# A change to a kernel

A Trainium2 kernel in Tile for eight cores. Each change is traced through the code before it is run; then its result is given, and at the end why.

## The inputs

From the reference program:

~~~python
kernel_name = 'mk_adj_preln_d4_adj_r2_f5057c'
~~~

The reference program's inputs, by name, type and shape, before any split over the cores:

~~~text
x: bfloat16 [4096, 128]
adj: bfloat16 [4096, 4096]
L0_gnn_W: bfloat16 [128, 256]
L0_gnn_b: bfloat16 [128]
L1_gnn_W: bfloat16 [128, 128]
L1_gnn_b: bfloat16 [128]
L2_gnn_W_msg: bfloat16 [128, 128]
L2_gnn_b_msg: bfloat16 [128]
L2_gnn_W_ih: bfloat16 [384, 128]
L2_gnn_W_hh: bfloat16 [384, 128]
L2_gnn_b_ih: bfloat16 [384]
L2_gnn_b_hh: bfloat16 [384]
L3_gnn_W1: bfloat16 [128, 128]
L3_gnn_b1: bfloat16 [128]
L3_gnn_W2: bfloat16 [128, 128]
L3_gnn_b2: bfloat16 [128]
~~~

## The kernel

This version passes the check below. Parts that the changes do not touch are left out, as marked.

~~~python
from contextlib import ExitStack, nullcontext
import concourse.bass as bass
from concourse import mybir
from concourse.masks import make_identity
F32 = mybir.dt.float32
BF16 = mybir.dt.bfloat16
FP16 = mybir.dt.float16
U16 = mybir.dt.uint16
U32 = mybir.dt.uint32
ALU = mybir.AluOpType
ACT = mybir.ActivationFunctionType
AX = mybir.AxisListType
GROUPS = [list(range(8))]
KEY_SHIFT = 2.0**-10
SQ_SCALE = 64.0
def input_shard_spec():
    rows = (("core_a", "core_b", "hbm"), None)
    return {"x": rows, "adj": rows}
def kernel(tc, ins, outs):
    nc = tc.nc
    out = outs[0]
    P = 128
    V, S, G, T = nc.vector, nc.scalar, nc.gpsimd, nc.tensor
    order = ExitStack()
    E = mybir.EngineType
    def manual(*engines):
        order.close()
        order.enter_context(tc.manual_schedule(engines=set(engines)))
    SYNC = mybir.DependencyInfo(mybir.DependencyClass.Sync, mybir.DependencyReason.DATA)
    with ExitStack() as es:
        es.enter_context(order)
        manual(E.PE)
        keep = es.enter_context(tc.sbuf_pool(name="keep", bufs=1))
        work = es.enter_context(tc.sbuf_pool(name="work", bufs=2))
        tiny = es.enter_context(tc.sbuf_pool(name="tiny", bufs=6))
        dram = es.enter_context(tc.tile_pool(name="dram", bufs=1, space=bass.MemoryType.DRAM))
        nat_es = ExitStack()
        nat = nat_es.enter_context(tc.sbuf_pool(name="nat", bufs=1, reuse_waits="tile"))
        x_bf = keep.tile([P, 4, P], BF16, name="x_bf")
        nc.sync.dma_start(out=x_bf[:], in_=ins["x"].rearrange("(p c) d -> p c d", c=4))
        adj_nat = [nat.tile([P, 4, 512], BF16, name=f"adj_nat{r}") for r in range(8)]
        adj_v = ins["adj"].rearrange("(p c) j -> p c j", c=4)
        def load(name, shape, src, eng=nc.sync):
            t = keep.tile(shape, BF16, name=name)
            eng.dma_start(out=t[:], in_=src)
            return t
        row = lambda n: ins[n].rearrange("(o d) -> o d", o=1)
        col = lambda n: ins[n].rearrange("(d o) -> d o", o=1)
        def load_adj(r, cs=slice(0, 4)):
            return nc.sync.dma_start(out=adj_nat[r][:, cs, :], in_=adj_v[:, cs, r * 512 : (r + 1) * 512])
# ... lines 51 to 54 left out
        ones = keep.tile([P, P], BF16, name="ones")
        V.memset(ones[:], 1.0)
        eps5 = keep.tile([P, 1], F32, name="eps5")
        V.memset(eps5[:], 1e-5)
        eps10 = keep.tile([P, 1], F32, name="eps10")
        V.memset(eps10[:], 1e-10)
        scr = keep.tile([P, 2], F32, name="scr")
        S.activation(out=scr[:, :1], in_=eps5[:], func=ACT.Abs_reciprocal_sqrt)
        mhp = keep.tile([P, 4], F32, name="mhp")
        V.memset(mhp[:], -0.5)
        ident = keep.tile([P, P], BF16, name="ident")
        make_identity(nc, ident[:])
        c32 = keep.tile([P, P], FP16, name="c32")
        V.memset(c32[:], 0.0)
        V.memset(c32[:32, :], SQ_SCALE / 32)
        V.memset(c32[32:33, :], SQ_SCALE)
        c32e = keep.tile([96, P], FP16, name="c32e")
# ... lines 72 to 74 left out
        mhalf = keep.tile([P, 33], F32, name="mhalf")
        V.memset(mhalf[:], -0.5 / SQ_SCALE)
        brow = keep.tile([2, 512], BF16, name="brow")
        V.memset(brow[:], 0.0)
        adjT = [keep.tile([P, 4, 512], BF16, name=f"adjT{r}") for r in range(8)]
        def rsqrt_act(dst, v, bias=0.0):
            S.activation(out=dst, in_=v, func=ACT.Abs_reciprocal_sqrt, bias=bias)
        def layer_norm(x, dst, extra=None, pool=False):
            n = len(x)
            st = tiny.tile([P, 4, 6], F32, name="st")
            mv = tiny.tile([P, 4, 2], F32, name="mv")
# ... lines 86 to 88 left out
            rs = tiny.tile([P, 4], F32, name="rs")
            if pool:
                ve = tiny.tile([P, 4], F32, name="ve")
# ... lines 92 to 95 left out
            xm = work.tile([P, 4, P], F32, name="xm", tag="xm")
# ... lines 97 to 105 left out
        def ln_stats(x):
            n = len(x)
            st = tiny.tile([P, 4, 6], F32, name="st")
            mv = tiny.tile([P, 4, 2], F32, name="mv")
# ... lines 110 to 113 left out
            rs = tiny.tile([P, 4], F32, name="rs")
            rsqrt_act(rs[:, :n], mv[:, :n, 1], eps5[:])
            xm = work.tile([P, 4, P], F32, name="xm", tag="xm")
# ... lines 117 to 119 left out
        def ln_out(stats, dst, extra=None):
            rs, xm = stats
            for c in range(len(dst)):
                if extra is None:
                    last = V.tensor_scalar(out=dst[c], in0=xm[:, c, :], scalar1=rs[:, c : c + 1], scalar2=None, op0=ALU.mult)
                else:
                    last = V.tensor_scalar(out=dst[c], in0=xm[:, c, :], scalar1=rs[:, c : c + 1], scalar2=extra[:, c : c + 1], op0=ALU.mult, op1=ALU.mult)
            return last
        h0 = keep.tile([P, 4, P], BF16, name="h0")
        h0_last, _ = layer_norm([x_bf[:, c, :] for c in range(4)], [h0[:, c, :] for c in range(4)])
        h_all0 = nat.tile([P, 8, 4, P], BF16, name="h_all0")
# ... lines 131 to 133 left out
        def after_h0(d):
            tc.add_manual_dep(d.ins, h0_last.ins.name, SYNC, reason="h0 first")
# ... lines 136 to 153 left out
        keys = [keep.tile([P, 4, 1024], F32, name=f"key{i}") for i in range(2)]
# ... lines 155 to 158 left out
        X_all = keep.tile([P, 4, 8, P], FP16, name="X_all")
        G.memset(X_all[:], 0.0)
        shifts = keep.tile([P, 7], U32, name="shifts")
        G.iota(shifts[:], [[1, 7]], base=5, channel_multiplier=0, allow_small_or_imprecise_dtypes=True)
        prow = keep.tile([P, 4], U32, name="prow")
        G.iota(prow[:], [[0, 4]], base=0, channel_multiplier=32, allow_small_or_imprecise_dtypes=True)
        bitm = keep.tile([P, 7], U32, name="bitm")
        G.memset(bitm[:], 1)
        m05 = keep.tile([P, 1], F32, name="m05")
        G.memset(m05[:], -0.5)
        m6 = keep.tile([P, 1], F32, name="m6")
        V.memset(m6[:], -6.0)
        codes0 = keep.tile([P, 4, 28], BF16, name="codes0")
        V.memset(codes0[:], 0.0)
        def bit_codes(dst, src):
            b = tiny.tile([P, 4, 7], U32, name="bits", bufs=2)
            V.tensor_tensor(out=b[:], in0=src.unsqueeze(2).to_broadcast([P, 4, 7]), in1=shifts[:].unsqueeze(1).to_broadcast([P, 4, 7]), op=ALU.logical_shift_right)
            V.tensor_scalar(out=b[:], in0=b[:], scalar1=1, scalar2=None, op0=ALU.bitwise_and)
            V.tensor_scalar(out=dst, in0=b[:], scalar1=2.0, scalar2=-1.0, op0=ALU.mult, op1=ALU.add)
        code32 = keep.tile([P, 32], F32, name="code32")
        G.iota(code32[:], [[1, 32]], base=0, channel_multiplier=0, allow_small_or_imprecise_dtypes=True)
        def agg_mm(ps, h, src, r, t, start, stop):
            T.matmul(ps[:], lhsT=src, rhs=adjT[r][:, t, h * 256 : (h + 1) * 256], start=start, stop=stop)
        def evac_T(ps, name):
            sb = work.tile([P, 256], BF16, name=name)
            S.copy(out=sb[:], in_=ps[:, :256])
            return sb
        waits = {}
        def send_half(cc, h, hall, src):
            with tc.issue_after(waits[id(cc)].ins) if h else nullcontext():
                incs = []
                for c in (2 * h, 2 * h + 1):
                    incs.append(cc.remote_dma_broadcast_einops(hall[:, c], src[:, c, :], remote_sem=cc.sems[c], repeat="R p d -> S p R d"))
                for c in (2 * h, 2 * h + 1):
                    waits[id(cc)] = cc.wait_inc(cc.sems[c], incs[c % 2], acquire=[hall[:, c]])
        def gathered(name, pool=keep):
            return pool.tile([P, 4, 8, P], BF16, name=name)
        x1 = keep.tile([P, 4, P], F32, name="x1")
        g1 = keep.tile([P, 4, P], BF16, name="g1")
        hA1 = gathered("hA1")
        rsum = keep.tile([P, 4], F32, name="rsum")
        dinv = keep.tile([P, 4], F32, name="dinv")
        dd = keep.tile([P, 4], F32, name="dd")
        sqrs = keep.tile([P, 4], F32, name="sqrs")
        top2 = keep.tile([P, 4, 32], F32, name="top2")
        wgT = keep.tile([P, 768], BF16, name="wgT")
        one1 = keep.tile([P, 1], F32, name="one1")
        V.memset(one1[:], 1.0)
        with tc.psum_pool(name="psF", bufs=1, reuse_waits="tile") as psF:
            aggs = [psF.tile([P, 256], F32, name=f"agg{h}") for h in range(2)]
            rp = psF.tile([P, 4], F32, name="rp")
            h0T = keep.tile([P, 512], BF16, name="h0T")
            w0T = keep.tile([P, 256], BF16, name="w0T")
            def transF(dst, srcs):
                pt = psF.tile([P, 512], BF16, name="ptw", tag="o", bufs=2)
                for i, s in enumerate(srcs):
                    T.transpose(pt[:, i * P : (i + 1) * P], s, ident[:])
                V.tensor_copy(out=dst, in_=pt[:, : len(srcs) * P])
            def TR(r):
                for tt in range(2):
                    pt = psF.tile([P, 2, 512], BF16, name="ptb", tag="ptb", bufs=3)
                    for t in range(2):
                        for c in range(4):
                            T.transpose(pt[:, t, c * P : (c + 1) * P], adj_nat[r][:, c, 2 * tt + t : 2 * tt + t + 4 * 127 + 1 : 4], ident[:])
                    (V.tensor_copy if tt == 0 else S.copy)(out=adjT[r][:, 2 * tt : 2 * tt + 2, :], in_=pt[:])
            def TR_half(r, h):
                for tt in range(2):
                    pt = psF.tile([P, 2, 256], BF16, name="pth", tag="ptb", bufs=3)
                    for t in range(2):
                        for i in range(2):
                            tq = 2 * tt + t
                            T.transpose(pt[:, t, i * P : (i + 1) * P], adj_nat[r][:, 2 * h + i, tq : tq + 4 * 127 + 1 : 4], ident[:])
                    (V.tensor_copy if tt == 0 else S.copy)(out=adjT[r][:, 2 * tt : 2 * tt + 2, h * 256 : (h + 1) * 256], in_=pt[:])
            def AG(r, hs=(0, 1)):
                for h in hs:
                    for t in range(4):
                        agg_mm(aggs[h], h, h_all0[:, r, t, :], r, t, r == 0 and t == 0, r == 7 and t == 3)
            def RS(r):
                for t in range(4):
                    for c in range(4):
                        T.matmul(rp[:, c : c + 1], lhsT=adjT[r][:, t, c * P : (c + 1) * P], rhs=ones[:, :1],
                                 start=(r == 0 and t == 0 and c == 0), stop=(r == 7 and t == 3), skip_group_check=True)
            os_ = []
            def o_pre(h):
                o = psF.tile([P, 2, P], F32, name="o", tag="o", bufs=2)
                T.matmul(o[:], lhsT=ones[:1, :], rhs=b0r[:].unsqueeze(1).to_broadcast([1, 2, P]), start=True, stop=True)
                for i in range(2):
                    c = 2 * h + i
                    T.matmul(o[:, i, :], lhsT=h0T[:, c * P : (c + 1) * P], rhs=w0T[:, :P], start=False, stop=False, skip_group_check=True)
                os_.append(o)
            aTs = [None, None]
            def o_fin(h):
                for i in range(2):
                    T.matmul(os_[h][:, i, :], lhsT=aTs[h][:, i * P : (i + 1) * P], rhs=w0T[:, P:], start=False, stop=True, skip_group_check=True)
            for i in range(24):
                pt = psF.tile([P, 512], F32, name="ptx", tag="ptb", bufs=3) if i % 8 == 0 else pt
# ... lines 255 to 275 left out
            def upd0(h):
                hs = slice(2 * h, 2 * h + 2)
                V.scalar_tensor_tensor(out=x1[:, hs, :], in0=os_[h][:], scalar=0.0, in1=x_bf[:, hs, :], op0=ALU.max, op1=ALU.add)
            with tc.collective(replica_groups=GROUPS, shared_outs=[hA1[:, c] for c in range(4)], sems=4) as cc:
# ... lines 280 to 286 left out
                ptg = psF.tile([P, 1024], BF16, name="ptg", tag="ptb", bufs=3)
                for i, t in enumerate([wih[:, g, :] for g in range(3)] + [whh[:, g, :] for g in range(3)]):
                    T.transpose(ptg[:, i * P : (i + 1) * P], t, ident[:])
                S.copy(out=wgT[:], in_=ptg[:, :768])
                ln = ln_stats([x1[:, 2 + i, :] for i in range(2)])
# ... lines 292 to 295 left out
        with tc.psum_pool(name="psum", bufs=2, reuse_waits="tile") as psum:
            def trans(dst, srcs, eng=V):
                pt = psum.tile([P, 1024], BF16, name="pt", tag="o")
                for i, s in enumerate(srcs):
                    T.transpose(pt[:, i * P : (i + 1) * P], s, ident[:])
                (V.tensor_copy if eng is V else S.copy)(out=dst, in_=pt[:, : len(srcs) * P])
            def aggregate(h_all, extra=None, hooks={}, post_jA=None, post_jAB=None):
                ps = [psum.tile([P, 256], F32, name=f"agg{h}", tag="agg") for h in range(2)]
# ... lines 304 to 320 left out
            def keep_warm(n, tag="o"):
                ws = psum.tile([P, 512], F32, name="ws", tag=tag)
                for i in range(n):
                    T.matmul(ws[:], lhsT=ident[:], rhs=adjT[i % 8][:, 0, :], start=True, stop=True)
            w1mT = keep.tile([P, 256], BF16, name="w1mT")
            def bcast_row(name, rw):
                pb = psum.tile([P, P], F32, name="pb", tag="o")
                T.matmul(pb[:], lhsT=ones[:1, :], rhs=rw, start=True, stop=True)
                t = keep.tile([P, P], F32, name=name)
                S.copy(out=t[:], in_=pb[:])
                return t
# ... lines 332 to 335 left out
            bmc = keep.tile([P, 1], F32, name="bmc")
            b31c = keep.tile([P, 1], F32, name="b31c")
            ctab = keep.tile([28, 4, P], BF16, name="ctab")
            def side_work():
                with tc.issue_after(l0_last.ins):
                    cnat = tiny.tile([P, 4, 7], BF16, name="cnat", bufs=1)
                    bit_codes(cnat[:], prow[:])
                    V.tensor_tensor(out=bitm[:], in0=bitm[:], in1=shifts[:], op=ALU.logical_shift_left)
                    for k in range(4):
                        V.tensor_copy(out=codes0[:, k, 7 * k : 7 * k + 7], in_=cnat[:, k, :])
                    V.tensor_copy(out=bmc[:], in_=bmc_bf[:])
                    V.tensor_copy(out=b31c[:], in_=b31c_bf[:])
            def side_work2():
                ptc = psum.tile([28, 4, P], BF16, name="ptc", tag="o")
                for k in range(4):
                    T.transpose(ptc[:, k, :], codes0[:, k, :], ident[:])
                S.copy(out=ctab[:], in_=ptc[:])
            def own_rows(ps, h):
                for i in range(2):
                    T.matmul(ps[:, i * P : (i + 1) * P], lhsT=g1[:, 2 * h + i, :], rhs=ident[:], start=False, stop=True, skip_group_check=True)
            aTl = {}
            o1 = {}
            def evacA(ps):
                aTl[0] = evac_T(ps[0], "aT")
            def dense1(h):
                o = psum.tile([P, 2, P], F32, name="o")
                for i in range(2):
                    T.matmul(o[:, i, :], lhsT=aTl[h][:, i * P : (i + 1) * P], rhs=w1mT[:, :P], start=True, stop=True)
                o1[h] = o
            agg1 = aggregate(hA1, own_rows, hooks={0: evacA, 4: lambda ps: dense1(0)}, post_jA=side_work)
            h2T = keep.tile([P, 512], BF16, name="h2T")
            def h2_trans(h):
                trans(h2T[:, h * 256 : (h + 1) * 256], [h2[:, 2 * h + i, :] for i in range(2)])
            x2 = keep.tile([P, 4, P], F32, name="x2")
            h2 = keep.tile([P, 4, P], BF16, name="h2")
            hA2 = gathered("hA2")
            hhs, sss = {}, {}
            def norm1_a(h):
                hh = work.tile([P, 2, P], F32, name="hh")
                for i in range(2):
                    c = 2 * h + i
                    V.scalar_tensor_tensor(out=hh[:, i, :], in0=o1[h][:, i, :], scalar=dinv[:, c : c + 1], in1=b1b[:], op0=ALU.mult, op1=ALU.add)
                hhs[h] = hh
            def norm1_b(h):
                sqs = work.tile([P, P], F32, name="sqs")
                ss = tiny.tile([P, 2], F32, name="ss")
                for i in range(2):
                    S.activation(out=sqs[:], in_=hhs[h][:, i, :], func=ACT.Square, accum_out=ss[:, i : i + 1])
                ssc = tiny.tile([P, 2], F32, name="ssc")
                V.tensor_scalar_max(out=ssc[:], in0=ss[:], scalar1=1e-24)
                rn = tiny.tile([P, 2], F32, name="rn")
                rsqrt_act(rn[:], ssc[:])
                for i in range(2):
                    c = 2 * h + i
                    V.scalar_tensor_tensor(out=x2[:, c, :], in0=hhs[h][:, i, :], scalar=rn[:, i : i + 1], in1=x1[:, c, :], op0=ALU.mult, op1=ALU.add)
# ... lines 391 to 408 left out
            def gate_pre(h):
                grz = psum.tile([P, 2, 2, P], F32, name="grz", tag="grz")
                gn = psum.tile([P, 2, 2, P], F32, name="gn", tag="gn")
# ... lines 412 to 415 left out
                for i in range(2):
                    c = 2 * h + i
                    lhsT = h2T[:, c * P : (c + 1) * P]
                    T.matmul(grz[:, :, i, :], lhsT=lhsT, rhs=wgT[:, 384:640], start=False, stop=False, skip_group_check=True)
                    T.matmul(gn[:, 1, i, :], lhsT=lhsT, rhs=wgT[:, 640:768], start=False, stop=False, skip_group_check=True)
                gates.append((grz, gn))
            dbc = keep.tile([P, 512], F32, name="dbc")
            def dbc_mm():
                for h in range(2):
                    dbp = psum.tile([P, 256], F32, name="dbp", tag="o")
                    for i in range(2):
                        dg, dgl = dgs[2 * h + i]
                        T.matmul(dbp[:, i * P : (i + 1) * P], lhsT=ones[:], rhs=dg[:], start=True, stop=False)
                        T.matmul(dbp[:, i * P : (i + 1) * P], lhsT=ones[:], rhs=dgl[:], start=False, stop=True)
                    S.copy(out=dbc[:, h * 256 : (h + 1) * 256], in_=dbp[:])
            msg = {}
            def msg_mm(h):
                mT = psum.tile([P, 256], F32, name="mT", tag="o")
                T.matmul(mT[:], lhsT=w1mT[:, P:], rhs=aTl[h][:], start=True, stop=True)
                msgT = work.tile([P, 256], BF16, name="msgT")
                S.activation(out=msgT[:], in_=mT[:], func=ACT.Relu, bias=bmc[:])
                msg[h] = msgT
            def gate_mm(h):
                grz, gn = gates[h]
                for i in range(2):
                    T.matmul(grz[:, :, i, :], lhsT=msg[h][:, i * P : (i + 1) * P], rhs=wgT[:, 0:256], start=False, stop=True, skip_group_check=True)
                for i in range(2):
                    T.matmul(gn[:, 0, i, :], lhsT=msg[h][:, i * P : (i + 1) * P], rhs=wgT[:, 256:384], start=False, stop=True, skip_group_check=True)
            gate_pre(0)
            rg, zg, zn, nn, u1 = {}, {}, {}, {}, {}
            def gru_gates(h):
                grz = gates[h][0]
                rg[h] = work.tile([P, 2, P], F32, name="rg")
                S.activation(out=rg[h][:], in_=grz[:, 0], func=ACT.Sigmoid)
                zg[h] = work.tile([P, 2, P], F32, name="zg")
                S.activation(out=zg[h][:], in_=grz[:, 1], func=ACT.Sigmoid)
                zn[h] = work.tile([P, 2, P], F32, name="zn")
                S.activation(out=zn[h][:], in_=grz[:, 1], func=ACT.Sigmoid, scale=-1.0)
                nn[h] = work.tile([P, 2, P], F32, name="nn")
                u1[h] = work.tile([P, 2, P], F32, name="u1")
            def gru_t(h):
                V.tensor_tensor(out=rg[h][:], in0=rg[h][:], in1=gates[h][1][:, 1], op=ALU.mult)
            def gru_t2(h):
                V.tensor_tensor(out=rg[h][:], in0=rg[h][:], in1=gates[h][1][:, 0], op=ALU.add)
            def gru_n(h):
                return S.activation(out=nn[h][:], in_=rg[h][:], func=ACT.Tanh)
            def gru_u(h, eng):
                hs = slice(2 * h, 2 * h + 2)
                eng.tensor_tensor(out=u1[h][:], in0=zg[h][:], in1=h2[:, hs, :], op=ALU.mult)
                eng.tensor_tensor(out=u1[h][:], in0=u1[h][:], in1=x2[:, hs, :], op=ALU.add)
            def gru_x(h):
                hs = slice(2 * h, 2 * h + 2)
                V.tensor_mul(out=nn[h][:], in0=nn[h][:], in1=zn[h][:])
                V.tensor_add(out=x3[:, hs, :], in0=nn[h][:], in1=u1[h][:])
            stats = {}
            def ln3_stats(h):
                st = tiny.tile([P, 4, 6], F32, name="st")
                mv = tiny.tile([P, 4, 2], F32, name="mv")
# ... lines 474 to 477 left out
                rs = tiny.tile([P, 4], F32, name="rs")
                ve = tiny.tile([P, 4], F32, name="ve")
                V.tensor_scalar_add(out=ve[:, :2], in0=mv[:, :2, 1], scalar1=1e-5)
                G.tensor_tensor(out=rs[:, :2], in0=ve[:, :2], in1=mhp[:, :2], op=ALU.pow)
                xm = work.tile([P, 4, P], F32, name="xm", tag="xm")
# ... lines 483 to 485 left out
            def ln3_out(h):
                rs, xm = stats[h]
                for i in range(2):
                    c = 2 * h + i
                    last = V.tensor_scalar(out=g3[:, c, :], in0=xm[:, i, :], scalar1=rs[:, i : i + 1], scalar2=dd[:, c : c + 1], op0=ALU.mult, op1=ALU.mult)
                return last
            x3 = keep.tile([P, 4, P], F32, name="x3")
            g3 = keep.tile([P, 4, P], BF16, name="g3")
            hA3 = gathered("hA3")
            def gates_A(ps):
                gate_mm(0)
                gru_gates(0)
                gate_pre(1)
            def between():
                h2_trans(1)
                side_work2()
# ... lines 502 to 504 left out
            for c in range(4):
                dgf = work.tile([P, P], F32, name="dgf")
                V.tensor_scalar_mul(out=dgf[:], in0=ident[:], scalar1=dd[:, c : c + 1])
                dg = keep.tile([P, P], BF16, name=f"dg{c}")
                V.tensor_copy(out=dg[:], in_=dgf[:])
                dgl = keep.tile([P, P], BF16, name=f"dgl{c}")
                V.tensor_sub(out=dgl[:], in0=dgf[:], in1=dg[:])
                dgs.append((dg, dgl))
            with tc.collective(replica_groups=GROUPS, shared_outs=[hA3[:, c] for c in range(4)], sems=4) as cc:
# ... lines 514 to 517 left out
                aTl[1] = work.tile([P, 256], BF16, name="aT")
# ... lines 519 to 539 left out
            tab = dram.tile([4096, P], BF16, name="tab")
            tab_v = tab[:].rearrange("(p c r) d -> p c r d", p=P, c=4)
            for h, dep in ((0, g3_last), (1, w3)):
                d = nc.sync.dma_start(out=tab_v[:, 2 * h : 2 * h + 2], in_=hA3[:, 2 * h : 2 * h + 2])
                tc.add_manual_dep(d.ins, dep.ins.name, SYNC, reason="behind the second half's exchange")
            zT = keep.tile([P, 2, 256], BF16, name="zT")
            X = keep.tile([33, 2, 256], FP16, name="X")
            nsq = keep.tile([P, 4], F32, name="nsq")
            z_all = gathered("z_all")
            zsqs, zf, xrs, sps = {}, {}, {}, {}
            def z_evac(ps, h):
                aT = work.tile([P, 256], BF16, name="aT")
                V.tensor_tensor(out=aT[:], in0=ps[h][:], in1=dbc[:, h * 256 : (h + 1) * 256], op=ALU.mult)
                aTl[h] = aT
            def z_mm(h):
                zp = psum.tile([P, 256], F32, name="zp", tag="o")
                T.matmul(zp[:], lhsT=w31[:], rhs=aTl[h][:], start=True, stop=True)
                zf[h] = work.tile([P, 256], F32, name="zf")
                S.activation(out=zf[h][:], in_=zp[:], func=ACT.Identity, bias=b31c[:])
            def z_out(h):
                V.scalar_tensor_tensor(out=zT[:, h, :], in0=zf[h][:], scalar=0.1, in1=zf[h][:], op0=ALU.mult, op1=ALU.max)
                zsq = work.tile([P, 256], F32, name="zsq")
                S.activation(out=zsq[:], in_=zT[:, h, :], func=ACT.Square)
                zsqs[h] = zsq
            def own_z(c):
                return zT[:].rearrange("p h d -> p (h d)")[:, c * P : (c + 1) * P]
            def half_z(pd, c, j, k, first=True):
                T.matmul(pd, lhsT=own_z(c), rhs=z_all[:, j, 4 * k : 4 * k + 4, :], start=first, stop=not first)
            def half_x(pd, j, k):
                T.matmul(pd, lhsT=c32e[:], rhs=X_all[:96, j, 4 * k : 4 * k + 4, :], start=False, stop=True)
            def half_x2(pd, j, k, first):
                rows = slice(64 * k, 64 * k + 64)
                T.matmul(pd, lhsT=c32[rows, :], rhs=X_all[rows, j, 4 * k : 4 * k + 4, :], start=first, stop=not first)
            def dup_x(j):
                nc.sync.dma_start(out=X_all[64:97, j, 4:8, :], in_=X_all[0:33, j, 4:8, :])
            def key_hi(c, j):
                return keys[c % 2][:, j, :].bitcast(FP16).rearrange("p (n two) -> p n two", two=2)[:, :, 1]
            def key_out(dst, pd, c):
                S.activation(out=dst, in_=pd, func=ACT.Identity, scale=2.0, bias=nsq[:, c : c + 1])
            def key_max(c, j):
                V.max(out=top2[:, c, 8 * j : 8 * j + 8], in_=keys[c % 2][:, j, :])
            def sq_mm(h):
                sp = psum.tile([33, 256], F32, name="sp", tag="o")
                T.matmul(sp[:], lhsT=mhalf[:], rhs=zsqs[h][:], start=True, stop=True)
                sps[h] = sp
            def sq_a(h):
                V.tensor_copy(out=X[:, h, :], in_=sps[h][:])
            def sq_b(h):
                V.tensor_sub(out=X[32:33, h, :], in0=sps[h][32:33, :], in1=X[32:33, h, :])
            sqcs = {}
            def own_sq_mm(h):
                sqcs[h] = psum.tile([P, 2], F32, name="sqc", tag="o")
                for i in range(2):
                    T.matmul(sqcs[h][:, i : i + 1], lhsT=zsqs[h][:, i * P : (i + 1) * P], rhs=mhalf[:, :1], start=True, stop=True)
            def own_sq(h):
                V.tensor_scalar(out=nsq[:, 2 * h : 2 * h + 2], in0=sqcs[h][:], scalar1=2.0 * SQ_SCALE, scalar2=-KEY_SHIFT, op0=ALU.mult, op1=ALU.add)
            with tc.collective(replica_groups=GROUPS, shared_outs=[z_all[:, c] for c in range(4)] + [X_all[:33, c] for c in range(4)], sems=8) as cc:
                def tx(dst, src, h, k):
                    zi = src[:].rearrange("p h (c d) -> p (h c) d", c=2)
                    return [cc.remote_dma_broadcast_einops(dst[: src.shape[0], c], zi[:, c], remote_sem=cc.sems[k + c], repeat="R p d -> S p R d") for c in (2 * h, 2 * h + 1)]
                def wt(dst, h, k, incs):
                    for c in (2 * h, 2 * h + 1):
                        w = cc.wait_inc(cc.sems[k + c], incs[c % 2], acquire=[dst[:33, c] if dst is X_all else dst[:, c]])
                    return w
                def zA(ps):
                    z_mm(0)
# ... lines 606 to 617 left out
                early = [[psum.tile([P, 512], F32, name="pd0", tag=t) for t in ("grz", "gn")] for u in range(2)]
                def early_z(u):
                    for k in range(2):
                        half_z(early[u][k][:], 0, u, k)
                def early_x(u):
                    for k in range(2):
                        half_x(early[u][k][:], u, k)
                        key_out(key_hi(0, u)[:, k * 512 : (k + 1) * 512], early[u][k][:], 0)
# ... lines 626 to 632 left out
                sq_a(1)
                sq_b(1)
                with tc.issue_after(w.ins):
                    i3 = tx(X_all, X, 1, 4)
                    w = wt(z_all, 1, 0, i1)
                    w = wt(X_all, 1, 4, i3)
                early_z(1)
                early_x(1)
                dup_x(0); dup_x(1)
                key_max(0, 0)
                own_sq_mm(1)
                own_sq(1)
                key_max(0, 1)
            x3b = keep.tile([P, 4, P], F32, name="x3b")
            for c in range(4):
                d = G.tensor_tensor(out=x3b[:, c, :], in0=x3[:, c, :], in1=side["b2b"][:], op=ALU.add)
                tc.add_manual_dep(d.ins, g3_last.ins.name, SYNC, reason="behind layer 3's features")
        nat_es.close()
        late = es.enter_context(tc.sbuf_pool(name="late", bufs=1, reuse_waits="tile"))
        top = keep.tile([P, 4, 8], F32, name="top")
        idx = keep.tile([P, 4, 4], U32, name="idx")
        qi = keep.tile([P, 4, 4], U32, name="qi")
        mask = late.tile([P, 16, 32], F32, name="mask")
        ohT = late.tile([P, 16, P], BF16, name="ohT")
        gk = [[late.tile([P, P], BF16, name=f"gk{c}_{k}") for k in range(4)] for c in range(4)]
        sw = keep.tile([P, 16], F32, name="sw")
        de = keep.tile([P, 4], F32, name="de")
        ratio = keep.tile([P, 4], F32, name="ratio")
        rat_all = keep.tile([P, 4, 8], F32, name="rat_all")
        ratA = keep.tile([P, 8, 2], F32, name="ratA")
        g4 = keep.tile([P, 4, P], BF16, name="g4")
        rinv = keep.tile([P, 4], F32, name="rinv")
        G.tensor_tensor(out=rinv[:], in0=dd[:], in1=dd[:], op=ALU.mult)
        hA4 = gathered("hA4", late)
        sdiag = late.tile([P, 16, P], BF16, name="sdiag")
        y = late.tile([P, 4, P], BF16, name="y")
        y_all = [late.tile([P, 8, 2, P], BF16, name=f"y_all{h}") for h in range(2)]
        ratio_bf = keep.tile([P, 4, 8], BF16, name="ratio_bf")
        manual(E.PE, E.DVE, E.Activation, E.Pool)
        with tc.psum_pool(name="psD", bufs=3, reuse_waits="tile") as psD:
            agg4b = [psD.tile([P, 512], F32, name=f"agg4{h}", tag=f"agg4{h}", bufs=1) for h in range(2)]
            agg4 = [t[:, :256] for t in agg4b]
            def unit(c, j):
                pd = psD.tile([P, 2, 512], F32, name="pd")
                if c == 0:
                    for k in range(2):
                        half_z(pd[:, k, :], c, j, k)
                    for k in range(2):
                        half_x(pd[:, k, :], j, k)
                else:
                    z_first = j % 2 == 0
                    if z_first:
                        for k in range(2):
                            half_z(pd[:, k, :], c, j, k)
                    for k in range(2):
                        half_x2(pd[:, k, :], j, k, not z_first)
                    if not z_first:
                        for k in range(2):
                            half_z(pd[:, k, :], c, j, k, False)
                key_out(key_hi(c, j), pd[:].rearrange("p a b -> p (a b)"), c)
            def top_(c):
                V.max(out=top[:, c, :], in_=top2[:, c, :])
            def idx_(c, eng=G):
                eng.tensor_copy(out=idx[:, c, :], in_=top[:, c, :].bitcast(U16).rearrange("p (k two) -> p k two", two=2)[:, :4, 0])
            def keep_warm4(n):
                spare = psD.tile([P, 512], F32, name="spare", tag="pd")
                for i in range(n):
                    T.matmul(spare[:], lhsT=ident[:], rhs=adjT[i % 8][:, 0, :], start=True, stop=True)
            def gather(c, k):
                G.indirect_dma_start(
                    out=gk[c][k][:], out_offset=None, in_=tab[:],
                    in_offset=bass.IndirectOffsetOnAxis(ap=idx[:, c, k : k + 1], axis=0),
                )
            code = {}
            bt = late.tile([P, 4, 4, 7], U32, name="bt")
            def bits(c):
                V.tensor_tensor(out=bt[:, c], in0=idx[:, c, :].unsqueeze(2).to_broadcast([P, 4, 7]), in1=bitm[:].unsqueeze(1).to_broadcast([P, 4, 7]), op=ALU.bitwise_and)
            def code_(c):
                code[c] = late.tile([P, 4, 7], BF16, name=f"code{c}")
                S.activation(out=code[c][:], in_=bt[:, c], func=ACT.Sign, bias=m05[:])
            def code_v1(c):
                code[c] = late.tile([P, 4, 7], BF16, name=f"code{c}")
                V.tensor_scalar(out=code[c][:], in0=bt[:, c], scalar1=0, scalar2=None, op0=ALU.is_gt)
            def code_v2(c):
                V.tensor_scalar(out=code[c][:], in0=code[c][:], scalar1=2.0, scalar2=-1.0, op0=ALU.mult, op1=ALU.add)
            def mask_q():
                V.tensor_scalar(out=qi[:], in0=idx[:], scalar1=31, scalar2=None, op0=ALU.bitwise_and)
            def mask_h(h):
                V.tensor_tensor(
                    out=mask[:, 8 * h : 8 * h + 8, :],
                    in0=code32[:].unsqueeze(1).to_broadcast([P, 8, 32]),
                    in1=qi[:, 2 * h : 2 * h + 2, :].rearrange("p c k -> p (c k)").unsqueeze(2).to_broadcast([P, 8, 32]),
                    op=ALU.is_equal,
                )
            codeT = {}
            poT = {}
            def onehot_T1a(c):
                poT[c] = psD.tile([28, P], BF16, name="po", tag="pd")
                T.transpose(poT[c][:], code[c][:].rearrange("p k b -> p (k b)"), ident[:])
            def onehot_T1b(c, eng=S):
                codeT[c] = late.tile([28, P], BF16, name=f"codeT{c}")
                if eng is S:
                    S.copy(out=codeT[c][:], in_=poT[c][:])
                else:
                    V.tensor_copy(out=codeT[c][:], in_=poT[c][:])
            po2 = {}
            def onehot_T2a(c):
                po2[c] = psD.tile([P, 4, P], F32, name="po", tag="pd")
                for k in range(4):
                    T.matmul(po2[c][:, k, :], lhsT=ctab[:, k, :], rhs=codeT[c][:], start=True, stop=True)
            def onehot_T2b(c, eng=S):
                if eng is S:
                    S.activation(out=ohT[:, c * 4 : (c + 1) * 4, :], in_=po2[c][:], func=ACT.Relu, bias=m6[:])
                else:
                    V.tensor_scalar(out=ohT[:, c * 4 : (c + 1) * 4, :], in0=po2[c][:], scalar1=-6.0, scalar2=0.0, op0=ALU.add, op1=ALU.max)
            d2 = tiny.tile([P, 16], F32, name="d2", bufs=1)
            rs2 = tiny.tile([P, 4], F32, name="rs2", bufs=1)
            def d2v(c0, n):
                return d2[:, 4 * c0 : 4 * (c0 + n)]
            def d2_a(c0, n, eng=G):
                topv = top[:, c0 : c0 + n, :].bitcast(FP16).rearrange("p c (k two) -> p c k two", two=2)[:, :, :4, 1]
                eng.tensor_scalar(out=d2v(c0, n).rearrange("p (c k) -> p c k", c=n), in0=topv, scalar1=KEY_SHIFT, scalar2=0.0, op0=ALU.add, op1=ALU.min)
            def d2_b(c0, n, eng=G):
                eng.tensor_scalar(out=d2v(c0, n), in0=d2v(c0, n), scalar1=-65504.0, scalar2=None, op0=ALU.max)
            def weights(c0, n):
                cs = slice(c0, c0 + n)
                dv = d2[:, 4 * c0 : 4 * (c0 + n)]
                S.activation(out=dv, in_=dv, func=ACT.Ln, scale=-1.0, bias=eps10[:])
                S.activation(out=dv, in_=dv, func=ACT.Exp, scale=0.5)
                for c in range(c0, c0 + n):
                    S.activation(out=sw[:, 4 * c : 4 * c + 4], in_=d2[:, 4 * c : 4 * c + 4], func=ACT.Exp, scale=-0.5, accum_out=rs2[:, c : c + 1])
                for c in range(c0, c0 + n):
                    S.activation(out=rs2[:, c : c + 1], in_=rs2[:, c : c + 1], func=ACT.Ln, scale=rinv[:, c : c + 1], bias=one1[:])
                S.activation(out=ratio[:, cs], in_=rs2[:, cs], func=ACT.Exp, scale=-0.5)
            def weights_a(c):
                dv = d2[:, 4 * c : 4 * c + 4]
                S.activation(out=dv, in_=dv, func=ACT.Ln, scale=-1.0, bias=eps10[:])
            def weights_b(c):
                dv = d2[:, 4 * c : 4 * c + 4]
                S.activation(out=dv, in_=dv, func=ACT.Exp, scale=0.5)
                S.activation(out=sw[:, 4 * c : 4 * c + 4], in_=dv, func=ACT.Exp, scale=-0.5, accum_out=rs2[:, c : c + 1])
            def weights_c(c):
                S.activation(out=rs2[:, c : c + 1], in_=rs2[:, c : c + 1], func=ACT.Ln, scale=rinv[:, c : c + 1], bias=one1[:])
                S.activation(out=ratio[:, c : c + 1], in_=rs2[:, c : c + 1], func=ACT.Exp, scale=-0.5)
            def scale_own(c, eng=V):
                if eng is S:
                    S.mul(out=g4[:, c, :], in_=g3[:, c, :], mul=ratio[:, c : c + 1])
                else:
                    eng.tensor_scalar_mul(out=g4[:, c, :], in0=g3[:, c, :], scalar1=ratio[:, c : c + 1])
            def agg4_mm(h, src, r, t, start, stop):
                T.matmul(agg4[h], lhsT=src, rhs=adjT[r][:, t, h * 256 : (h + 1) * 256], start=start, stop=stop)
            def lap2(h, c, lo=0, hi=8):
                for r in range(lo, hi):
                    agg4_mm(h, hA4[:, c, r, :], r, c, c == 0 and r == 0, c == 3 and r == 7)
            with tc.collective(replica_groups=GROUPS, shared_outs=[ratA[:], rat_all[:, 2], rat_all[:, 3]] + [hA4[:, c] for c in range(4)], sems=7) as cc:
                def tx_g4(c):
                    return cc.remote_dma_broadcast_einops(hA4[:, c], g4[:, c, :], remote_sem=cc.sems[c], repeat="R p d -> S p R d")
                def tx_r(dst, src, k, pat):
                    return cc.remote_dma_broadcast_einops(dst, src, remote_sem=cc.sems[k], repeat=pat)
                units = [(c, j) for c in range(4) for j in range(4)]
                for n, (c, j) in enumerate(units):
                    if n >= 2:
                        unit(c, j)
                        key_max(c, j)
                    if (c, j) in ((0, 2), (0, 3)):
                        dup_x(j)
                    if n == 3:
                        top_(0); idx_(0); d2_a(0, 1); d2_b(0, 1)
                        for k in range(4):
                            gather(0, k)
                    elif n == 4:
                        bits(0)
                    elif n == 6:
                        weights_a(0)
                    elif n == 7:
                        weights_b(0)
                        top_(1)
                    elif n == 8:
                        weights_c(0)
                        scale_own(0, S)
                        gi = [tx_g4(0)]
                        idx_(1); d2_a(1, 1); d2_b(1, 1)
                        for k in range(2):
                            gather(1, k)
                    elif n == 9:
                        bits(1)
                        code_(0)
                    elif n == 11:
                        weights(1, 1)
                        scale_own(1, S)
                        rA = tx_r(ratA[:], ratio[:, 0:2], 4, "R p c -> S p R c")
                        gi.append(tx_g4(1))
                        gather(1, 2)
                        code_(1)
                        top_(2); idx_(2); d2_a(2, 1); d2_b(2, 1)
                        gather(1, 3); gather(2, 0)
                        cc.wait_inc(cc.sems[0], gi[0], acquire=[hA4[:, 0]])
                        cc.wait_inc(cc.sems[4], rA, acquire=[ratA[:]])
                        cc.wait_inc(cc.sems[1], gi[1], acquire=[hA4[:, 1]])
                        gather(2, 1); gather(2, 2)
                    elif n == 12:
                        bits(2)
                    elif n == 13:
                        lap2(0, 0)
                    elif n == 14:
                        weights_a(2)
                        lap2(1, 0)
                onehot_T1a(0); onehot_T1a(1)
                weights_b(2)
                onehot_T1b(0); onehot_T1b(1)
                weights_c(2)
                scale_own(2, S)
                code_(2)
                r2 = tx_r(rat_all[:, 2], ratio[:, 2:3], 5, "R p c -> S p (R c)")
                gi.append(tx_g4(2))
                gather(2, 3)
                top_(3); d2_a(3, 1, V); idx_(3, V); d2_b(3, 1, V); bits(3)
                code_v1(3)
                gather(3, 0)
                cc.wait_inc(cc.sems[5], r2, acquire=[rat_all[:, 2]])
                cc.wait_inc(cc.sems[2], gi[2], acquire=[hA4[:, 2]])
                lap2(0, 1)
                onehot_T2a(0); onehot_T2a(1)
                onehot_T2b(0)
                lap2(1, 1)
                onehot_T1a(2)
                keep_warm4(3)
                weights(3, 1)
                scale_own(3, S)
                r3 = tx_r(rat_all[:, 3], ratio[:, 3:4], 6, "R p c -> S p (R c)")
                onehot_T2b(1, V)
                code_v2(3)
                onehot_T1b(2, V)
                lap2(0, 2)
                onehot_T1a(3)
                onehot_T2a(2)
                mask_q(); mask_h(0)
                onehot_T1b(3, V)
                lap2(1, 2, 0, 4)
                onehot_T2a(3)
                onehot_T2b(2); onehot_T2b(3)
                lap2(1, 2, 4, 8)
                gi.append(tx_g4(3))
                gather(3, 1)
                mask_h(1)
                V.tensor_copy(out=ratio_bf[:, 0:2, :].rearrange("p c r -> p r c"), in_=ratA[:])
                V.tensor_copy(out=ratio_bf[:, 2], in_=rat_all[:, 2])
                cc.wait_inc(cc.sems[6], r3, acquire=[rat_all[:, 3]])
                gather(3, 2)
                cc.wait_inc(cc.sems[3], gi[3], acquire=[hA4[:, 3]])
                gather(3, 3)
            V.tensor_copy(out=ratio_bf[:, 3], in_=rat_all[:, 3])
            prs = {}
            def pr_(h):
                prs[h] = psD.tile([P, 8, 32], F32, name="pr", tag="pd")
                for k in range(8):
                    T.matmul(prs[h][:, k, :], lhsT=ohT[:, 8 * h + k, :], rhs=ratio_bf[:].rearrange("p c r -> p (c r)"), start=True, stop=True)
            pr_(0)
            pr_(1)
            sel = late.tile([P, 16, 32], F32, name="sel")
            wv = keep.tile([P, 16], F32, name="wv")
            def sel_(h):
                hs = slice(8 * h, 8 * h + 8)
                V.tensor_tensor(out=sel[:, hs, :], in0=prs[h][:], in1=mask[:, hs, :], op=ALU.mult)
            def wv_a(h):
                hs = slice(8 * h, 8 * h + 8)
                V.tensor_reduce(out=wv[:, hs], in_=sel[:, hs, :], axis=AX.X, op=ALU.add)
            def wv_b(h):
                hs = slice(8 * h, 8 * h + 8)
                V.tensor_mul(out=wv[:, hs], in0=wv[:, hs], in1=sw[:, hs])
            def diag_(c):
                for i in range(4 * c, 4 * c + 4):
                    if i == 13:
                        G.tensor_scalar_mul(out=sdiag[:, i, :], in0=ident[:], scalar1=wv[:, i : i + 1])
                    elif i % 8 in (2, 5, 7) or i == 15:
                        S.mul(out=sdiag[:, i, :], in_=ident[:], mul=wv[:, i : i + 1])
                    else:
                        V.tensor_scalar_mul(out=sdiag[:, i, :], in0=ident[:], scalar1=wv[:, i : i + 1])
            def near(c):
                h, i = divmod(c, 2)
                for k in range(4):
                    T.matmul(agg4b[h][:, i * P : (i + 1) * P], lhsT=gk[c][k][:], rhs=sdiag[:, c * 4 + k, :], start=False, stop=True, skip_group_check=True)
            def o4_mm(c):
                h, i = divmod(c, 2)
                o = psD.tile([P, P], F32, name="o4", tag="pd")
                T.matmul(o[:], lhsT=aTl[h][:, i * P : (i + 1) * P], rhs=w32[:], start=True, stop=True)
                V.scalar_tensor_tensor(out=y[:, c, :], in0=o[:], scalar=de[:, c : c + 1], in1=x3b[:, c, :], op0=ALU.mult, op1=ALU.add)
            with tc.collective(replica_groups=GROUPS, shared_outs=[t[:] for t in y_all], sems=2) as cc:
                def tx_y(h):
                    return cc.remote_dma_broadcast_einops(y_all[h][:], y[:, 2 * h : 2 * h + 2, :], remote_sem=cc.sems[h], repeat="R p c d -> S p R c d")
                sel_(0); sel_(1); wv_a(0)
                V.tensor_mul(out=de[:], in0=ratio[:], in1=dd[:])
                wv_b(0)
                diag_(0); diag_(1)
                wv_a(1)
                lap2(0, 3)
                lap2(1, 3, 0, 4)
                near(0); near(1)
                aTl[0] = evac_T(agg4b[0], "aT")
                wv_b(1)
                diag_(2)
                lap2(1, 3, 4, 8)
                o4_mm(0); o4_mm(1)
                i0 = tx_y(0)
                diag_(3)
                near(2); near(3)
                aTl[1] = evac_T(agg4b[1], "aT")
                o4_mm(2); o4_mm(3)
                i1 = tx_y(1)
                cc.wait_inc(cc.sems[0], i0, acquire=[y_all[0][:]])
                cc.wait_inc(cc.sems[1], i1, acquire=[y_all[1][:]])
            for h in range(2):
                nc.sync.dma_start(out=out.rearrange("(r p c) d -> p r c d", r=8, c=4)[:, :, 2 * h : 2 * h + 2, :], in_=y_all[h][:])
~~~

## The check

Each version is built for the chip and then run in the instruction-level simulator with its race detector on. The run must end, and the outputs must be finite and agree with the reference within bounds. A version can fail by a data race, a semaphore race, a deadlock, NaN or inf, wrong values, a read of memory that it has not written, or a refusal by the build. The simulator fills memory that was never written with NaN and refuses most reads of bytes that still belong to an earlier tile. Tile gives a tile its slot at its first write; tiles of one tag take their slots in the order in which the code first writes them, while other ready work may be reordered; a deadlock over slots is found when the kernel is built. The race detector takes semaphore waits and drains, with what follows from them, as order. Queue order serves between TensorE's matmuls and transposes, except in the row-tile case below; on another engine it does not order a compute instruction's write after an earlier compute instruction's read, whatever the distance. It also counts as data races, when nothing orders them, two engines on one PSUM bank and 32-partition quadrant, reads included; two matmuls from different row tiles of one tiling mode into one bank and quadrant; and two Pool instructions in which different Q7 cores both read or both write the same 16 partitions, the cores being counted from each operand's start partition. A wait on an engine's compute instruction covers its earlier compute instructions. Most reads of SBUF or PSUM bytes last written under another tensor's name are refused, padding included.

## Change 1, to the kernel above

~~~diff
--- before.py
+++ after.py
@@ -668,6 +668,8 @@
         y = late.tile([P, 4, P], BF16, name="y")
         y_all = [late.tile([P, 8, 2, P], BF16, name=f"y_all{h}") for h in range(2)]
         ratio_bf = keep.tile([P, 4, 8], BF16, name="ratio_bf")
+        zeros = keep.tile([P, P], BF16, name="zeros")
+        G.memset(zeros[:], 0.0)
         manual(E.PE, E.DVE, E.Activation, E.Pool)
         with tc.psum_pool(name="psD", bufs=3, reuse_waits="tile") as psD:
             agg4b = [psD.tile([P, 512], F32, name=f"agg4{h}", tag=f"agg4{h}", bufs=1) for h in range(2)]
@@ -694,10 +696,9 @@
                 V.max(out=top[:, c, :], in_=top2[:, c, :])
             def idx_(c, eng=G):
                 eng.tensor_copy(out=idx[:, c, :], in_=top[:, c, :].bitcast(U16).rearrange("p (k two) -> p k two", two=2)[:, :4, 0])
-            def keep_warm4(n):
-                spare = psD.tile([P, 512], F32, name="spare", tag="pd")
+            def keep_warm4(h, n):
                 for i in range(n):
-                    T.matmul(spare[:], lhsT=ident[:], rhs=adjT[i % 8][:, 0, :], start=True, stop=True)
+                    T.matmul(agg4[h], lhsT=zeros[:], rhs=adjT[i % 8][:, 0, :256], start=False, stop=False)
             def gather(c, k):
                 G.indirect_dma_start(
                     out=gk[c][k][:], out_offset=None, in_=tab[:],
@@ -767,12 +768,15 @@
             def weights_a(c):
                 dv = d2[:, 4 * c : 4 * c + 4]
                 S.activation(out=dv, in_=dv, func=ACT.Ln, scale=-1.0, bias=eps10[:])
-            def weights_b(c):
+            def weights_b1(c):
                 dv = d2[:, 4 * c : 4 * c + 4]
                 S.activation(out=dv, in_=dv, func=ACT.Exp, scale=0.5)
+            def weights_b2(c):
+                dv = d2[:, 4 * c : 4 * c + 4]
                 S.activation(out=sw[:, 4 * c : 4 * c + 4], in_=dv, func=ACT.Exp, scale=-0.5, accum_out=rs2[:, c : c + 1])
-            def weights_c(c):
+            def weights_c1(c):
                 S.activation(out=rs2[:, c : c + 1], in_=rs2[:, c : c + 1], func=ACT.Ln, scale=rinv[:, c : c + 1], bias=one1[:])
+            def weights_c2(c):
                 S.activation(out=ratio[:, c : c + 1], in_=rs2[:, c : c + 1], func=ACT.Exp, scale=-0.5)
             def scale_own(c, eng=V):
                 if eng is S:
@@ -805,43 +809,57 @@
                     elif n == 6:
                         weights_a(0)
                     elif n == 7:
-                        weights_b(0)
+                        weights_b1(0)
                         top_(1)
                     elif n == 8:
-                        weights_c(0)
-                        scale_own(0, S)
-                        gi = [tx_g4(0)]
+                        weights_b2(0)
+                    elif n == 9:
+                        weights_c1(0)
                         idx_(1); d2_a(1, 1); d2_b(1, 1)
+                        bits(1)
                         for k in range(2):
                             gather(1, k)
-                    elif n == 9:
-                        bits(1)
-                        code_(0)
+                    elif n == 10:
+                        weights_c2(0)
+                        scale_own(0, G)
+                        gi = [tx_g4(0)]
                     elif n == 11:
-                        weights(1, 1)
-                        scale_own(1, S)
+                        weights_a(1)
+                        weights_b1(1)
+                        gather(1, 2)
+                        top_(2); idx_(2); d2_a(2, 1); d2_b(2, 1)
+                    elif n == 12:
+                        weights_b2(1)
+                        bits(2)
+                        gather(1, 3)
+                    elif n == 13:
+                        weights_c1(1)
+                        weights_c2(1)
+                        scale_own(1, G)
                         rA = tx_r(ratA[:], ratio[:, 0:2], 4, "R p c -> S p R c")
                         gi.append(tx_g4(1))
-                        gather(1, 2)
-                        code_(1)
-                        top_(2); idx_(2); d2_a(2, 1); d2_b(2, 1)
-                        gather(1, 3); gather(2, 0)
+                        gather(2, 0)
                         cc.wait_inc(cc.sems[0], gi[0], acquire=[hA4[:, 0]])
                         cc.wait_inc(cc.sems[4], rA, acquire=[ratA[:]])
                         cc.wait_inc(cc.sems[1], gi[1], acquire=[hA4[:, 1]])
+                        lap2(0, 0)
                         gather(2, 1); gather(2, 2)
-                    elif n == 12:
-                        bits(2)
-                    elif n == 13:
-                        lap2(0, 0)
                     elif n == 14:
                         weights_a(2)
                         lap2(1, 0)
-                onehot_T1a(0); onehot_T1a(1)
-                weights_b(2)
-                onehot_T1b(0); onehot_T1b(1)
-                weights_c(2)
+                weights_b1(2)
+                code_(0)
+                weights_b2(2)
+                code_(1)
+                weights_c1(2)
+                keep_warm4(0, 2)
+                onehot_T1a(0)
+                lap2(0, 1)
+                onehot_T1a(1)
+                weights_c2(2)
+                onehot_T1b(0)
                 scale_own(2, S)
+                onehot_T1b(1)
                 code_(2)
                 r2 = tx_r(rat_all[:, 2], ratio[:, 2:3], 5, "R p c -> S p (R c)")
                 gi.append(tx_g4(2))
@@ -851,27 +869,26 @@
                 gather(3, 0)
                 cc.wait_inc(cc.sems[5], r2, acquire=[rat_all[:, 2]])
                 cc.wait_inc(cc.sems[2], gi[2], acquire=[hA4[:, 2]])
-                lap2(0, 1)
+                lap2(1, 1, 0, 4)
                 onehot_T2a(0); onehot_T2a(1)
                 onehot_T2b(0)
-                lap2(1, 1)
+                lap2(1, 1, 4, 8)
+                keep_warm4(1, 2)
                 onehot_T1a(2)
-                keep_warm4(3)
                 weights(3, 1)
                 scale_own(3, S)
                 r3 = tx_r(rat_all[:, 3], ratio[:, 3:4], 6, "R p c -> S p (R c)")
                 onehot_T2b(1, V)
                 code_v2(3)
                 onehot_T1b(2, V)
-                lap2(0, 2)
+                keep_warm4(1, 2)
                 onehot_T1a(3)
-                onehot_T2a(2)
                 mask_q(); mask_h(0)
                 onehot_T1b(3, V)
-                lap2(1, 2, 0, 4)
-                onehot_T2a(3)
+                lap2(0, 2)
+                onehot_T2a(2); onehot_T2a(3)
+                lap2(1, 2)
                 onehot_T2b(2); onehot_T2b(3)
-                lap2(1, 2, 4, 8)
                 gi.append(tx_g4(3))
                 gather(3, 1)
                 mask_h(1)
@@ -902,9 +919,7 @@
                 V.tensor_mul(out=wv[:, hs], in0=wv[:, hs], in1=sw[:, hs])
             def diag_(c):
                 for i in range(4 * c, 4 * c + 4):
-                    if i == 13:
-                        G.tensor_scalar_mul(out=sdiag[:, i, :], in0=ident[:], scalar1=wv[:, i : i + 1])
-                    elif i % 8 in (2, 5, 7) or i == 15:
+                    if i in (2, 5, 7, 10, 13, 14):
                         S.mul(out=sdiag[:, i, :], in_=ident[:], mul=wv[:, i : i + 1])
                     else:
                         V.tensor_scalar_mul(out=sdiag[:, i, :], in0=ident[:], scalar1=wv[:, i : i + 1])
@@ -930,11 +945,10 @@
                 near(0); near(1)
                 aTl[0] = evac_T(agg4b[0], "aT")
                 wv_b(1)
-                diag_(2)
+                diag_(2); diag_(3)
                 lap2(1, 3, 4, 8)
                 o4_mm(0); o4_mm(1)
                 i0 = tx_y(0)
-                diag_(3)
                 near(2); near(3)
                 aTl[1] = evac_T(agg4b[1], "aT")
                 o4_mm(2); o4_mm(3)
~~~

### Trace

1. The hunks, in the diff's order.
 - New `zeros` [128,128] BF16 in `keep` (256 bytes a partition), with a Pool memset.
 - `keep_warm4(h, n)` drops its `spare` tile (tag `pd`) and accumulates `zeros` products into `agg4[h]`.
 - `weights_b` and `weights_c` split into b1/b2 and c1/c2.
 - Loop steps n=7 to 13 are reordered (`idx`, `d2`, `bt`, `rs2`, `ratio`, `g4`, gathers, sems 0, 1 and 4), and `scale_own(0/1)` moves to Pool.
 - After the loop: `code_(0/1)`, T1a, T1b and `lap2` are moved, with warm calls between them, changing the `pd` order.
 - `diag_` uses ACT for six indices and Vector for the rest.
 - `diag_(3)` moves ahead of `lap2(1, 3, 4, 8)`.

2. `zeros` is written whole by `G.memset(zeros[:], 0.0)` before any `keep_warm4`, under its own name; Tile makes PE wait for Pool. Operands are `lhsT=zeros[:]` [128,128] and `adjT[i % 8][:, 0, :256]` [128,256], both BF16 in SBUF; output is [128,256] F32 in one bank. That is legal. With n=2 only `adjT[0]` and `adjT[1]` are read, both written by TR in the first phase. Growth is 256 bytes, and the total cannot be formed with hidden tiles.

3. Does a warm matmul disturb the layer-4 sum? `lap2(0, 0)` opens with `start` true at c=0, r=0, at n=13. `keep_warm4(0, 2)` is issued after the loop, so after that start and before `lap2(0, 1)`. `lap2(1, 0)` at n=14 opens half 1; both `keep_warm4(1, 2)` calls come after `lap2(1, 1, 4, 8)` and before `lap2(1, 2)`. The stop comes only at c=3, r=7. By the Trainium skill's PSUM page a matmul without `first_mm` adds where the bit is set. The first lap set the bits on columns 0 to 255, and each product is 0 times finite adjacency. PE is in manual order and its matmuls complete in program order. No other engine touches these banks before `evac_T`. The sum is unchanged.

4. Values per c across the loop.
 - c=0: `d2_b` at n=3, `weights_a` n=6, b1 n=7, b2 n=8, c1 n=9, c2 and `scale_own(0, G)` n=10, then `gi = [tx_g4(0)]`.
 - c=1: `top_(1)` at n=7 after units 4 to 7; `idx_`, `d2`, `bits(1)` at n=9; a and b1 at n=11, b2 at n=12, c1 and c2 at n=13.
 - c=2: `top_(2)` at n=11 after units 8 to 11, `idx_(2)` then `d2` at n=11, `bits(2)` n=12, a at n=14, the remainder after the loop.
 
 Each chain keeps Ln, Exp, Exp with accumulator, Ln, Exp. `rA` sends `ratio[:, 0:2]` at n=13, after c2(0) and c2(1). Every gather follows its `idx_`: (1,0..1) n=9, (1,2) n=11, (1,3) n=12, (2,0..2) n=13. No call to a removed name remains.

5. Is `scale_own` on Pool legal and ordered? `eng.tensor_scalar_mul(out=g4[:, c, :], in0=g3[:, c, :], scalar1=ratio[:, c : c + 1])` has SBUF operands only, all starting at partition 0, so core k keeps its own 16 partitions. `ratio` comes from ACT and the send reads `g4` from Pool's output; both are tile accesses for which Tile emits waits. c=2 and c=3 still use ACT on other slices.

6. Waits and removed blocks. The three waits (sems 0, 4, 1) move together from n=11 to n=13, still after their own sends: `gi[0]` from n=10, `rA` and `gi[1]` from n=13. Each sem is used once, so no other increment can meet a wait. `lap2(0, 0)` is now at n=13 just behind them, and `lap2(1, 0)` and `lap2(0, 1)` later still, so `hA4[:, 0]` and `hA4[:, 1]` are acquired first. `lap2(0, 2)` follows the sem 2 wait. Can PE and Pool block one another? Pool's wait needs every core's `ratio(1)` from ACT, behind `key_out(3, 1)`, whose matmuls PE issues in unit (3,1) before `lap2(0, 0)`. No core's send needs its own later PE work. No cycle.

7. Tag `pd`, three two-bank slots (6 banks, plus two for `agg4`, 8 in all). Calling the slot of unit (3,3) A, the new order of first writes is: T1a(0) B, T1a(1) C, T2a(0) A, T2a(1) B, T1a(2) C, T1a(3) A, T2a(2) B, T2a(3) C, pr0 A, pr1 B, then o4 C, A, B, C.
 - T2a(0) needs `key_out(3,3)`; T2a(1) needs `onehot_T1b(0)`; T1a(2) needs `onehot_T1b(1)`. All are earlier ACT work.
 - T1a(3) needs `onehot_T2b(0)`, written before `weights(3, 1)`.
 - T2a(2) needs `onehot_T2b(1, V)`; T2a(3) needs `onehot_T1b(2, V)`; both precede.
 - pr0 needs `onehot_T1b(3, V)`, pr1 `onehot_T2b(2)`, the first o4 `onehot_T2b(3)`, then `sel_(0)`, `sel_(1)`, and the first o4's own Vector reader.
 
 Every release precedes its claimant in the code, and the four engines run in code order. No slot deadlock.

8. Are codes ready? `code_(0)` and `code_(1)` are on ACT before T1a(0) and T1a(1); `bt` slices 0 and 1 date from n=4 and n=9. `code_(2)` precedes T1a(2). `code_v2(3)` precedes T1a(3). `codeT[2]` and `codeT[3]` precede T2a(2) and T2a(3), which precede their T2b. `late` tiles first written later each have their own name, so moving them shifts no slot.

9. `diag_`: i in (2, 5, 7, 10, 13, 14) goes to ACT, the other ten to Vector, so all 16 `sdiag` slices are written. `diag_(3)` reads `wv[:, 12:16]`, finished by `wv_b(1)` on the line above `diag_(2); diag_(3)`. It reads no PSUM, and o4's Vector work behind it is not needed by it. `near(2)` and `near(3)` still come after. `aTl[0]` is evacuated on ACT before the new multiplies. This hunk closes.

10. Weighing. No certain fault was found on the printed lines. The riskiest new access is the warm matmul accumulating into a live group; it closes on `start=False, stop=False` with zero weights, issued after `lap2(0, 0)` and `lap2(1, 0)` have opened the groups. Next is the Pool-written `g4` feeding a remote send, closed by Tile's tile dependency. The forecast is that the version passes.

Verdict before the run: it passes the check (chance of passing: 87 in 100).

### Result

The version passed the check.

## Why change 1 passed

A near version read memory that it had not written, or went out of bounds:

~~~text
concourse.bass_interp.WorkerFailure: Worker process crashed during simulation: 2 (exit code 1), 8 (exit code 1)
Worker 2 raised RuntimeError: Attempt to read data for sbuf tensor hA4_1339 (id: 194) accessed memory that's potentially conflicting with
- adj_nat2_114 (line 41, id: 9)
(The other workers' errors are in this exception's `raised`, and on stderr.)
~~~

From that version to this one:

~~~diff
--- before.py
+++ after.py
@@ -839,9 +839,9 @@
                         rA = tx_r(ratA[:], ratio[:, 0:2], 4, "R p c -> S p R c")
                         gi.append(tx_g4(1))
-                        lap2(0, 0)
                         gather(2, 0)
                         cc.wait_inc(cc.sems[0], gi[0], acquire=[hA4[:, 0]])
                         cc.wait_inc(cc.sems[4], rA, acquire=[ratA[:]])
                         cc.wait_inc(cc.sems[1], gi[1], acquire=[hA4[:, 1]])
+                        lap2(0, 0)
                         gather(2, 1); gather(2, 2)
                     elif n == 14:
~~~

The easiest place to break was the first read of `hA4[:, 0]` by `lap2(0, 0)` at n=13. `hA4` is in the pool `late`, opened after `nat_es.close()`, and the message shows that its bytes are in part those of `adj_nat2`. Its new contents come from the peers' broadcasts, and `cc.wait_inc` only declares that a semaphore will gain a count. This core's reads of an `acquire=` buffer wait for the count only when they are written after that declaration.

In this version `cc.wait_inc(cc.sems[0], gi[0], acquire=[hA4[:, 0]])` stands above `lap2(0, 0)`, so the matmuls wait for `hA4[:, 0]`. `lap2(1, 0)` and `lap2(0, 1)` come later still.

The near version differs only in having `lap2(0, 0)` before `gather(2, 0)` and that `wait_inc`. No acquire then covered its reads, and the simulator refused a read of `hA4_1339` as conflicting with `adj_nat2_114`. The message names the tensors, not the instruction; that the reader was `lap2(0, 0)` follows from the diff, since it reads `hA4[:, 0]` and is the only line moved.

The rule comes from the settled behaviour of `wait_inc`; the message and the one moved line bear it out.

On a chip. No chip run of this version is shown, and a pass in the simulator leaves that open.

The trace in hindsight. The forecast was right. Step 6 decided it: the three waits move to n=13 and `lap2(0, 0)` stands "just behind them", so `hA4[:, 0]` and `hA4[:, 1]` "are acquired first".

One statement in step 6 is false: "Pool's wait needs every core's `ratio(1)` from ACT". `wait_inc` by default executes nothing and holds no engine; here the counts hold back this core's later accesses to the acquired buffers, such as PE's reads in `lap2`. The finding of no cycle stands.

Step 10 named the warm matmul and the Pool-written `g4` as the riskiest accesses, whereas the near version broke at the order of `lap2(0, 0)` and its acquire, which step 6 had closed. The pass settles the space for `zeros`, which step 2 had left open, and agrees with steps 3 and 7 on the warm accumulation and the `pd` order.

To carry over. When reads of a remotely written buffer or its `wait_inc` are moved, check that every read is written after the declaration that acquires that buffer, since only later accesses wait for the count.
